# A change to a kernel

A Trainium2 kernel in raw Bass. Each change is traced through the code before it is run; then its result is given, and at the end why.

## The inputs

The reference program's inputs, by name, type and shape:

~~~text
x: float32 [32, 128, 32, 32]
L0_conv_gamma: float32 [128]
L0_conv_beta: float32 [128]
L0_conv_w_in: float32 [256, 128]
L0_conv_b_in: float32 [256]
L0_conv_w_ih: float32 [512, 256]
L0_conv_b_ih: float32 [512]
L0_conv_w_hh: float32 [512, 512]
L0_conv_b_hh: float32 [512]
L0_conv_w_out: float32 [128, 512]
L0_conv_b_out: float32 [128]
L1_attn_Wq: float32 [128, 128]
L1_attn_bq: float32 [128]
L1_attn_Wk: float32 [128, 128]
L1_attn_bk: float32 [128]
L1_attn_Wv: float32 [128, 128]
L1_attn_bv: float32 [128]
L1_attn_Wo: float32 [128, 128]
L1_attn_bo: float32 [128]
L1_attn_Ws: float32 [128, 1]
L1_attn_bs: float32 [1]
L1_ffn_gate_w: float32 [64, 128]
L1_ffn_gate_b: float32 [64]
L1_ffn_weight1: float32 [64, 129, 512]
L1_ffn_weight2: float32 [64, 513, 128]
~~~

## The kernel

This version passes the check below. Parts that the changes do not touch are left out, as marked.

~~~python
from contextlib import ExitStack
import concourse.bass as bass
from concourse import mybir
from concourse.alu_op_type import AluOpType as ALU
F32 = mybir.dt.float32
F16 = mybir.dt.float16
I32 = mybir.dt.int32
ACT = mybir.ActivationFunctionType
AX_X = mybir.AxisListType.X
B, C, L = 32, 128, 1024
GROUPS = 32
RIN, RH = 256, 512
KI, KH = RIN // 128, RH // 128
T = 8
NBLK = L // T
# ... lines 16 to 22 left out
LO_SCALE = 2.0 ** 12
NEG = -1.0e30
DECAY = 0.9048374180359595
SCALE = 1.0 / C ** 0.5
ACT_ID = ACT.Identity
class Chain:
    def __init__(self, eng, sem, base=0):
        self.eng, self.sem, self.base, self.n = eng, sem, base, 0
    def step(self, ins):
        self.n += 1
        ins.then_inc(self.sem, 1)
        self.eng.wait_ge(self.sem, self.base + self.n)
# ... lines 35 to 42 left out
    def sem(self, name):
        return self.ctx.enter_context(self.nc.semaphore(name))
def load_and_norm(nc, d, x_sb, scale_cb, shift_cb):
    NLOAD = 8
    PER = B // NLOAD
    with ExitStack() as ctx:
        st = Store(nc, ctx)
# ... lines 50 to 70 left out
        var_ready = st.sem("var_ready")
# ... lines 72 to 74 left out
        with nc.Block() as block:
# ... lines 76 to 90 left out
            def _(pool):
                nc.gpsimd.memset(half_neg[:], -0.5).then_inc(pow_ready, 1)
                pool.wait_ge(pow_ready, 1)
                pool.wait_ge(var_ready, 1)
                nc.gpsimd.tensor_tensor(gr[:], t2[:], half_neg[:], ALU.pow).then_inc(rstd_ready, 1)
                pool.wait_ge(var_ready, 2)
                nc.gpsimd.tensor_tensor(bn[:, 3:4], bn[:, 2:3], half_neg[:, 0:1], ALU.pow).then_inc(rstd_ready, 1)
            @block.vector
            def _(dve):
# ... lines 100 to 112 left out
                ch = Chain(dve, dve_step)
                v.tensor_copy(moments[:, 0, :], mv[:, :, 0]).then_inc(moments_ready, 1)
                ch.step(v.tensor_tensor(t1[:], mv[:, :, 0], mv[:, :, 0], ALU.mult))
                v.tensor_tensor(moments[:, 1, :], t1[:], mv[:, :, 1], ALU.add).then_inc(moments_ready, 1)
                dve.wait_ge(group_ready, 1)
                ch.step(v.tensor_copy(gn[:], ps_gn[:]))
                ch.step(v.tensor_tensor(t1[:], gn[:, 0, :], gn[:, 0, :], ALU.mult))
                ch.step(v.tensor_tensor(t1[:], gn[:, 1, :], t1[:], ALU.subtract))
                v.tensor_scalar(t2[:], t1[:], 1e-5, None, ALU.add).then_inc(var_ready, 1)
                dve.wait_ge(rstd_ready, 1)
                ch.step(v.tensor_tensor(t1[:], mv[:, :, 0], gn[:, 0, :], ALU.subtract))
                ch.step(v.tensor_tensor(vm[:], t1[:], gr[:], ALU.mult))
                ch.step(v.tensor_tensor(t1[:], gr[:], gr[:], ALU.mult))
                ch.step(v.tensor_tensor(t1[:], t1[:], mv[:, :, 1], ALU.mult))
                ch.step(v.tensor_reduce(bn[:, 0:1], vm[:], AX_X, ALU.add))
                ch.step(v.tensor_scalar(bn[:, 1:2], bn[:, 0:1], 1.0 / B, None, ALU.mult))
                ch.step(v.tensor_scalar(t2[:], vm[:], bn[:, 1:2], None, ALU.subtract))
                ch.step(v.tensor_tensor(t2[:], t2[:], t2[:], ALU.mult))
                ch.step(v.tensor_tensor(e2[:], t1[:], t2[:], ALU.add))
                ch.step(v.tensor_reduce(bn[:, 4:5], e2[:], AX_X, ALU.add))
                v.tensor_scalar(bn[:, 2:3], bn[:, 4:5], 1.0 / B, 1e-5, ALU.mult, ALU.add).then_inc(var_ready, 1)
                dve.wait_ge(rstd_ready, 2)
                dve.wait_ge(params_loaded, 48)
                ch.step(v.tensor_tensor(bn[:, 5:6], bn[:, 3:4], gamma[:], ALU.mult))
                ch.step(v.tensor_scalar(scale_cb[:], gr[:], bn[:, 5:6], None, ALU.mult))
                ch.step(v.tensor_tensor(t1[:], gn[:, 0, :], gr[:], ALU.mult))
                ch.step(v.tensor_scalar(t1[:], t1[:], bn[:, 1:2], bn[:, 5:6], ALU.add, ALU.mult))
                ch.step(v.tensor_scalar(shift_cb[:], t1[:], -1.0, beta[:, 0:1], ALU.mult, ALU.add))
def rnn_layer(nc, d, x_sb, scale_cb, shift_cb, ln_r, ln_mr, spikes):
    with ExitStack() as ctx:
        st = Store(nc, ctx)
        w_in = st.sb("w_in", [C, RIN])
        w_ih = st.sb("w_ih", [128, KI, RH])
        xg_all = st.sb("xg_all", [128, 2, T, KH, B])
        w_hh = xg_all[:].rearrange("p a t k b -> p (a t k b)").rearrange("p (k m) -> p k m", k=KH)
        b_in = st.sb("b_in", [128, KI])
        b_ih = st.sb("b_ih", [128, KH])
        b_hh = st.sb("b_hh", [128, KH])
        b_g = st.sb("b_g", [128, KH])
        b_out = st.sb("b_out", [C, 1])
        stat_w = st.sb("stat_w", [C, 2, 32])
        ws = st.sb("ws", [C, 1])
        bs = st.sb("bs", [B, 1])
        mean_w = st.sb("mean_w", [C, C])
        w_abs = st.sb("w_abs", [128, 4, 2])
        w_scale = st.sb("w_scale", [128, 2, 2])
        w_hi = st.sb("w_hi", [128, KH, RH], F16)
        w_lo = st.sb("w_lo", [128, KH, RH], F16)
        w_hi_s = st.sb("w_hi_s", [128, KH, RH], F16)
        o_hi = st.sb("o_hi", [128, KH, C], F16)
        o_lo = st.sb("o_lo", [128, KH, C], F16)
        o_hi_s = st.sb("o_hi_s", [128, KH, C], F16)
        ws_c = st.sb("ws_c", [C, 1])
        h_hi = [st.sb(f"h_hi{p}", [128, KH, T, B], F16) for p in range(2)]
        h_lo = [st.sb(f"h_lo{p}", [128, KH, T, B], F16) for p in range(2)]
        h = [st.sb(f"h_{s}", [128, 2, B]) for s in "ab"]
        hi4 = [st.sb(f"hi4_{s}", [128, 2, B], F16) for s in "ab"]
        xg = [xg_all[:, p] for p in range(2)]
        pre = [[st.sb(f"pre{s}{i}", [128, 2, B]) for i in range(2)] for s in "ab"]
        xn = st.sb("xn", [C, T, B])
        xn_s = st.sb("xn_s", [C, T, B])
        tz = st.sb("tz", [128, KI, T * B])
        w_out = tz[:].rearrange("p k n -> p (k n)").rearrange("p (k m) -> p k m", k=KH)
        inp = st.sb("inp", [128, KI, T * B])
        yb = st.sb("yb", [C, T, B])
        y = st.sb("y", [C, T, B])
        ysq = st.sb("ysq", [C, T, B])
        rows = st.sb("rows", [96, B, T])
        sm = st.sb("sm", [B, 3, T])
        ln_t = st.sb("ln_t", [B, 5, T])
        one8 = st.sb("one8", [B, T])
        cur = [st.sb(f"cur{p}", [B, T]) for p in range(2)]
        half_neg = st.sb("half_neg2", [B, T])
        mem = st.sb("mem", [B, 1])
        memp = st.sb("memp", [B, T])
        ps_h = [[st.ps(f"ps_h{s}{i}", [128, 512]) for i in range(2)] for s in "ab"]
        ps_xg = [st.ps(f"ps_xg{i}", [128, 2, T * B]) for i in range(2)]
        ps_z = st.ps("ps_z", [128, KI, T * B])
        ps_y = st.ps("ps_y", [128, 512])
        loaded = st.sem("rnn_loaded")
        setup = st.sem("rnn_setup")
        mean_ready = st.sem("mean_ready")
        psum_ready = [st.sem(f"psum_ready_{s}") for s in "ab"]
        pre_ready = [st.sem(f"pre_ready_{s}") for s in "ab"]
        hi_ready = [st.sem(f"hi_ready_{s}") for s in "ab"]
        h_ready = [st.sem(f"h_ready_{s}") for s in "ab"]
        hi4_ready = [st.sem(f"hi4_ready_{s}") for s in "ab"]
        lo_ready = [st.sem(f"lo_ready_{s}") for s in "ab"]
        w_step = st.sem("w_step")
        w_max = st.sem("w_max")
        rows_ready = st.sem("rows_ready")
        rows_moved = st.sem("rows_moved")
        xn_step = st.sem("xn_step")
        xn_ready = st.sem("xn_ready")
        z_ready = st.sem("z_ready")
        tz_ready = st.sem("tz_ready")
        inp_ready = st.sem("inp_ready")
        xgp_ready = st.sem("xgp_ready")
        xg_ready = st.sem("xg_ready")
        yp_ready = st.sem("yp_ready")
        yb_ready = st.sem("yb_ready")
        y_ready = st.sem("y_ready")
# ... lines 215 to 226 stand in the diff
            return x_sb[:, :, bass.ds(g * T, T)].rearrange("c b l -> c l b")
        with nc.Block() as block:
            @block.sync
            def _(sp):
                for dst, name in ((w_in, "L0_conv_w_in"), (w_ih, "L0_conv_w_ih"),
                                  (b_in, "L0_conv_b_in"), (b_ih, "L0_conv_b_ih"),
                                  (b_hh, "L0_conv_b_hh"), (b_out, "L0_conv_b_out"), (ws, "L1_attn_Ws"),
                                  (mean_w, "c_mean")):
                    sp.dma_start(dst[:], d[name]).then_inc(loaded, 16)
                sp.dma_start(w_hh, d["L0_conv_w_hh"]).then_inc(loaded, 16)
                sp.dma_start(w_out, d["L0_conv_w_out"]).then_inc(loaded, 16)
                sp.dma_start(bs[:], d["L1_attn_bs"].partition_broadcast(B)).then_inc(loaded, 16)
                def move(g):
                    sp.wait_ge(rows_ready, g + 1)
                    if not isinstance(g, int) or g > 0:
                        sp.wait_ge(cur_ready, g)
                    for i in range(3):
                        sp.dma_start(sm[:, i, :], rows[32 * i:32 * i + 1, :, :]
                                     ).then_inc(rows_moved, 16)
                move(0)
                with sp.Fori(1, NBLK) as g:
                    move(g)
                sp.wait_ge(rows_moved, 48 * NBLK)
            def pe_inproj(pe, g):
                pe.wait_ge(xn_ready, g + 1)
                if not isinstance(g, int) or g > 0:
                    pe.wait_ge(inp_ready, g)
                for m in range(KI):
                    last = nc.tensor.matmul(ps_z[:, m, :], w_in[:, m * 128:(m + 1) * 128],
                                            xn[:].rearrange("c t b -> c (t b)"), start=(m == 0), stop=True,
                                            skip_group_check=True)
                last.then_inc(z_ready, 1)
            def pe_xgate(pe, g, m):
                if m == 0:
                    pe.wait_ge(inp_ready, g + 1)
                if m % 2 == 0 and (not isinstance(g, int) or g > 0):
                    pe.wait_ge(xg_ready, 2 * g - 1 + m // 2)
                for k in range(KI):
                    last = nc.tensor.matmul(ps_xg[m // 2][:, m % 2, :], w_ih[:, k, m * 128:(m + 1) * 128],
                                            inp[:, k, :], start=(m % 2 == 0 and k == 0), stop=(k == KI - 1),
                                            skip_group_check=True)
                if m % 2 == 1:
                    last.then_inc(xgp_ready, 1)
            def pe_yproj(pe, g, p, half):
                if half == 0 and after(g):
                    pe.wait_ge(rows_ready, g)
                for k in (2 * half, 2 * half + 1):
                    for n, (w, hx) in enumerate(((o_hi, h_hi), (o_lo, h_hi), (o_hi_s, h_lo))):
                        last = nc.tensor.matmul(ps_y[:, 0:T * B], w[:, k, :],
                                                hx[p][:, k].rearrange("q t b -> q (t b)"),
                                                start=(k == 0 and n == 0), stop=(k == KH - 1 and n == 2),
                                                skip_group_check=True)
                if half == 1:
                    last.then_inc(yp_ready, 1)
            def pe_stats(pe, g):
                pe.wait_ge(y_ready, g + 1)
                for i in range(2):
                    nc.tensor.matmul(ps_y[32 * i:32 * i + 32, 0:T * B], stat_w[:, i, :],
                                     y[:].rearrange("c t b -> c (t b)"), start=True, stop=True)
                pe.wait_ge(ysq_ready, g + 1)
                nc.tensor.matmul(ps_y[64:96, 0:T * B], stat_w[:, 0, :], ysq[:].rearrange("c t b -> c (t b)"),
                                 start=True, stop=True).then_inc(stp_ready, 1)
            def pe_block(pe, g, p, ahead1=True, ahead2=True, behind=True):
                for s in range(T):
                    i = s % 2
                    q, r = (p, s - 1) if s else (1 - p, T - 1)
                    def mm(half, ks, w, hx, first=False, last=False):
                        for k in ks:
                            for m in (2 * half, 2 * half + 1):
                                ins = nc.tensor.matmul(ps_h[half][i][:, (m % 2) * B:(m % 2 + 1) * B],
                                                       w[:, k, m * 128:(m + 1) * 128], hx[q][:, k, r, :],
                                                       start=(first and k == 0 and m % 2 == 0), stop=last,
                                                       skip_group_check=True)
                        if last:
                            ins.then_inc(psum_ready[half], 1)
                    lo_chunks, hi_chunks = (0, 1), (2, 3)
                    pe.wait_ge(hi_ready[0], g * T + s + 1)
                    for half in range(2):
                        mm(half, lo_chunks, w_hi, h_hi, first=True)
                        mm(half, lo_chunks, w_lo, h_hi)
                    pe.wait_ge(hi_ready[1], g * T + s + 1)
                    mm(0, hi_chunks, w_hi, h_hi)
                    mm(0, hi_chunks, w_lo, h_hi)
                    pe.wait_ge(lo_ready[0], g * T + s + 1)
                    mm(0, lo_chunks, w_hi_s, h_lo)
                    mm(1, lo_chunks, w_hi_s, h_lo)
                    pe.wait_ge(lo_ready[1], g * T + s + 1)
                    mm(0, hi_chunks, w_hi_s, h_lo, last=True)
                    mm(1, hi_chunks, w_hi, h_hi)
                    mm(1, hi_chunks, w_lo, h_hi)
                    mm(1, hi_chunks, w_hi_s, h_lo, last=True)
                    if s in (0, 1) and behind:
                        pe_yproj(pe, g - 1, 1 - p, s)
                    if s in (2, 3, 5, 6) and ahead1:
                        pe_xgate(pe, g + 1, (2, 3, 5, 6).index(s))
                    if s == 4 and behind:
                        pe_stats(pe, g - 1)
                    if s == 7 and ahead2:
                        pe_inproj(pe, g + 2)
            def act_z(act, g):
                act.wait_ge(z_ready, g + 1)
                if not isinstance(g, int) or g > 0:
                    act.wait_ge(inp_ready, g)
                for m in range(KI):
                    last = nc.scalar.activation(tz[:, m, :], ps_z[:, m, :], ACT.Tanh, bias=b_in[:, m:m + 1])
                last.then_inc(tz_ready, 1)
            def act_xg(act, g, p, half):
                act.wait_ge(xgp_ready, 2 * g + half + 1)
                for m in (2 * half, 2 * half + 1):
                    last = nc.scalar.activation(xg[p][:, :, m, :],
                                                ps_xg[half][:, m % 2, :].rearrange("q (t b) -> q t b", b=B),
                                                ACT_ID, bias=b_g[:, m:m + 1])
                last.then_inc(xg_ready, 1)
            def act_rows(act, g):
                act.wait_ge(stp_ready, g + 1)
                if not isinstance(g, int) or g > 0:
                    act.wait_ge(rows_moved, 48 * g)
                nc.scalar.copy(rows[:].rearrange("q b t -> q t b"),
                               ps_y[0:96, 0:T * B].rearrange("q (t b) -> q t b", b=B)).then_inc(rows_ready, 1)
            def act_y(act, g):
                act.wait_ge(yp_ready, g + 1)
                if after(g):
                    act.wait_ge(y_ready, g)
                nc.scalar.activation(yb[:], ps_y[:, 0:T * B].rearrange("c (t b) -> c t b", b=B), ACT_ID,
                                     bias=b_out[:, 0:1], scale=w_scale[:, 1, 1:2]).then_inc(yb_ready, 1)
            def act_block(act, g, p, ahead1=True, ahead2=True, behind=True):
                for s in range(T):
                    for half in range(2):
                        act.wait_ge(pre_ready[half], g * T + s + 1)
                        nc.scalar.activation(h_hi[p][:, 2 * half:2 * half + 2, s, :], pre[half][s % 2][:],
                                             ACT.Tanh).then_inc(hi_ready[half], 1)
                        nc.scalar.activation(h[half][:], pre[half][s % 2][:], ACT.Tanh).then_inc(h_ready[half], 1)
                    if s == 1 and behind:
                        act_y(act, g - 1)
                    if s == 3 and ahead1:
                        act_xg(act, g + 1, 1 - p, 0)
                    if s == 4 and behind:
                        act_rows(act, g - 1)
                    if s == 6 and ahead1:
                        act_xg(act, g + 1, 1 - p, 1)
                    if s == 7 and ahead2:
                        act_z(act, g + 2)
            def dve_inp(dve, g, m):
                if m == 0:
                    dve.wait_ge(tz_ready, g + 1)
                    if after(g):
                        dve.wait_ge(xgp_ready, 2 * g)
                ins = nc.vector.scalar_tensor_tensor(inp[:, m, :], ps_z[:, m, :], b_in[:, m:m + 1], tz[:, m, :],
# ... lines 375 to 399 stand in the diff
                    for half in range(2):
                        dve.wait_ge(psum_ready[half], g * T + s + 1)
                        nc.vector.scalar_tensor_tensor(
# ... lines 403 to 423 stand in the diff
                nc.gpsimd.tensor_tensor(xn_s[:], tokens(g), scale_cb[:].unsqueeze(1).to_broadcast([C, T, B]),
                                        ALU.mult).then_inc(xn_step, 1)
                pool.wait_ge(xn_step, g + 1)
                nc.gpsimd.tensor_tensor(xn[:], xn_s[:], shift_cb[:].unsqueeze(1).to_broadcast([C, T, B]),
                                        ALU.add).then_inc(xn_ready, 1)
            def pool_y(pool, g):
                pool.wait_ge(yb_ready, g + 1)
                if after(g):
                    pool.wait_ge(stp_ready, g)
                nc.gpsimd.tensor_tensor(y[:], yb[:], tokens(g), ALU.add).then_inc(y_ready, 1)
                pool.wait_ge(y_ready, g + 1)
# ... lines 435 to 450 stand in the diff
                if ahead2:
                    pool_xn(pool, g + 2)
                if behind:
                    pool_y(pool, g - 1)
                    pool_ln(pool, g - 1, 1 - p, behind2)
            FRONT, TAIL = 4, 2
            def run(eng, one):
                for g in range(FRONT):
                    one(eng, g, g % 2)
                with eng.Fori(0, (NBLK - FRONT - TAIL) // 2) as it:
                    for q in range(2):
                        one(eng, it * 2 + (FRONT + q), q)
                for g in range(NBLK - TAIL, NBLK):
                    one(eng, g, g % 2)
            def near(g, lo=0, hi=NBLK):
                return not isinstance(g, int) or lo <= g < hi
            @block.tensor
            def _(pe):
                pe.wait_ge(loaded, 16 * NLOADS)
                nc.tensor.matmul(ps_y[:, 0:1], mean_w[:], ws[:]).then_inc(mean_ready, 1)
                pe.wait_ge(setup, SETUP)
                pe_inproj(pe, 0)
                for m in range(KH):
                    pe_xgate(pe, 0, m)
                pe_inproj(pe, 1)
                run(pe, lambda e, g, p: pe_block(e, g, p, near(g + 1), near(g + 2), near(g - 1)))
                for half in range(2):
                    pe.wait_ge(lo_ready[half], L + 1)
                pe_yproj(pe, NBLK - 1, 1, 0)
                pe_yproj(pe, NBLK - 1, 1, 1)
                pe_stats(pe, NBLK - 1)
            @block.scalar
            def _(act):
                act.wait_ge(loaded, 16 * NLOADS)
                act.wait_ge(setup, SETUP)
                act_z(act, 0)
                act_xg(act, 0, 0, 0)
                act_xg(act, 0, 0, 1)
                act_z(act, 1)
                run(act, lambda e, g, p: act_block(e, g, p, near(g + 1), near(g + 2), near(g - 1)))
                act_y(act, NBLK - 1)
                act_rows(act, NBLK - 1)
            @block.vector
            def _(dve):
                v = nc.vector
                dve.wait_ge(loaded, 16 * NLOADS)
                v.tensor_reduce(w_abs[:, 0, 0:1], w_hh.rearrange("p k m -> p (k m)"), AX_X, ALU.max,
                                apply_absolute_value=True)
                v.tensor_reduce(w_abs[:, 0, 1:2], w_out.rearrange("p k m -> p (k m)"), AX_X, ALU.max,
                                apply_absolute_value=True).then_inc(w_max, 1)
                v.memset(mem[:], 0.0).then_inc(setup, 1)
                v.memset(half_neg[:], -0.5).then_inc(setup, 1)
                v.memset(one8[:], 1.0).then_inc(setup, 1)
                v.tensor_tensor(b_g[:], b_ih[:], b_hh[:], ALU.add).then_inc(setup, 1)
                for half in range(2):
                    ks = slice(2 * half, 2 * half + 2)
                    v.memset(h_hi[1][:, ks, T - 1, :], 0.0).then_inc(hi_ready[half], 1)
                    v.memset(h_lo[1][:, ks, T - 1, :], 0.0).then_inc(lo_ready[half], 1)
                dve.wait_ge(w_max, 2)
                ch = Chain(dve, w_step)
                ch.step(v.tensor_scalar(w_abs[:, 3, :], w_abs[:, 1, :], 1e-30, None, ALU.max))
                ch.step(v.tensor_scalar(w_abs[:, 2, :].bitcast(I32), w_abs[:, 3, :].bitcast(I32), 0x7F800000, None,
                                        ALU.bitwise_and))
                ch.step(v.reciprocal(w_abs[:, 3, :], w_abs[:, 2, :]))
                ch.step(v.tensor_scalar(w_scale[:, 0, :], w_abs[:, 3, :], W_TOP, None, ALU.mult))
                v.tensor_scalar(w_scale[:, 1, :], w_abs[:, 2, :], 1.0 / W_TOP, None, ALU.mult).then_inc(setup, 1)
                for i, (w, hi, lo, hi_s) in enumerate(((w_hh, w_hi, w_lo, w_hi_s), (w_out, o_hi, o_lo, o_hi_s))):
                    scale = w_scale[:, 0, i:i + 1]
                    ch.step(v.tensor_scalar(hi[:], w, scale, None, ALU.mult))
                    v.scalar_tensor_tensor(lo[:], w, scale, hi[:], ALU.mult, ALU.subtract).then_inc(setup, 1)
                    v.tensor_scalar(hi_s[:], hi[:], 1.0 / LO_SCALE, None, ALU.mult).then_inc(setup, 1)
                dve.wait_ge(mean_ready, 1)
                ch.step(v.tensor_tensor(ws_c[:], ws[:], ps_y[:, 0:1], ALU.subtract))
                v.memset(stat_w[:, 0, :], 1.0 / C).then_inc(setup, 1)
                v.tensor_copy(stat_w[:, 1, :], ws_c[:].to_broadcast([C, 32])).then_inc(setup, 1)
                dve.wait_ge(setup, SETUP)
# ... lines 527 to 537 stand in the diff
                nc.gpsimd.partition_all_reduce(w_abs[:, 1, :], w_abs[:, 0, :], 128, bass.bass_isa.ReduceOp.max
                                               ).then_inc(w_max, 1)
                pool.wait_ge(setup, SETUP)
                pool.wait_ge(loaded, 16 * NLOADS)
                pool_xn(pool, 0)
                pool_xn(pool, 1)
                run(pool, lambda e, g, p: pool_block(e, g, p, near(g + 2), near(g - 1), near(g - 2)))
                pool_y(pool, NBLK - 1)
                pool_ln(pool, NBLK - 1, 1)
def after(g, n=1):
    return not isinstance(g, int) or g >= n
def apart(eng, sem):
    eng.sem_inc(sem, 1)
def pipelined(eng, count, front, tail, one):
    for i in range(front):
        one(i, i // 2, i % 2)
    with eng.Fori(0, (count - front - tail) // 2) as it:
        for p in range(2):
            one(it * 2 + (front + p), it + front // 2, p)
    for i in range(count - tail, count):
        one(i, i // 2, i % 2)
def build_mask(nc, d, spikes, ln_r, ln_mr, mask, wvo, bvo):
    with ExitStack() as ctx:
        st = Store(nc, ctx)
        ones = st.sb("ones", [B, Q])
        key_bias = st.sb("key_bias", [Q, L])
        local_bias = st.sb("local_bias", [Q, L])
        tri = st.sb("tri", [Q, 2 * Q])
        wv_t = st.sb("wv_t", [C, C])
        wo = st.sb("wo", [C, C])
        bv = st.sb("bv", [C, 1])
        bv_cols = st.sb("bv_cols", [C, C])
        ps_n = st.ps("ps_n", [Q, 2, 512])
        ps_w = st.ps("ps_w", [C, 2, 512])
        loaded = st.sem("mask_loaded")
        ready = st.sem("mask_inputs_ready")
        counted = st.sem("counted")
        step = st.sem("mask_step")
        saved = st.sem("ln_saved")
        with nc.Block() as block:
            @block.sync
            def _(sp):
                for dst, name in ((tri, "c_tri"), (wv_t, "L1_attn_Wv"), (wo, "L1_attn_Wo"), (bv, "L1_attn_bv")):
                    sp.dma_start(dst[:], d[name]).then_inc(loaded, 16)
                sp.dma_start(d["s_ln"][0], ln_r[:]).then_inc(saved, 16)
                sp.dma_start(d["s_ln"][1], ln_mr[:]).then_inc(saved, 16)
                sp.wait_ge(saved, 32)
            @block.tensor
            def _(pe):
                pe.wait_ge(ready, 1)
                for h in range(2):
                    last = nc.tensor.matmul(ps_n[:, h, :], ones[:], spikes[:, h * 512:(h + 1) * 512])
                last.then_inc(counted, 1)
                pe.wait_ge(loaded, 64)
                nc.tensor.matmul(ps_w[:, 0, 0:C], wv_t[:], wo[:])
                pe.wait_ge(ready, 2)
                nc.tensor.matmul(ps_w[:, 1, 0:C], bv_cols[:], wo[:]).then_inc(counted, 1)
            @block.vector
            def _(dve):
                v = nc.vector
                v.memset(ones[:], 1.0).then_inc(ready, 1)
                dve.wait_ge(loaded, 64)
                v.tensor_copy(bv_cols[:], bv[:, 0:1].to_broadcast([C, C])).then_inc(ready, 1)
                dve.wait_ge(counted, 1)
                ch = Chain(dve, step)
                ch.step(v.tensor_scalar(key_bias[:], ps_n[:].rearrange("p a b -> p (a b)"), 0.5, NEG,
                                        ALU.is_lt, ALU.mult))
                ch.step(v.tensor_copy(local_bias[:], key_bias[:]))
                ch.step(v.memset(local_bias[:].rearrange("p (a b) -> p a b", b=STRIDE)[:, :, 0], NEG))
                ch.step(v.memset(local_bias[:, 0:FIRST], NEG))
                for i in range(NQ):
                    lo = 0 if i else Q
                    v.tensor_tensor(mask[:, i, lo:2 * Q], tri[:, lo:2 * Q],
                                    local_bias[:, (i - 1) * Q + lo:(i + 1) * Q], ALU.add)
                    v.tensor_copy(mask[:, i, 2 * Q:2 * Q + FIRST], key_bias[:, 0:FIRST])
                    v.tensor_copy(mask[:, i, 2 * Q + FIRST:],
                                  key_bias[:].rearrange("p (a b) -> p a b", b=STRIDE)[:, 1:, 0])
                dve.wait_ge(counted, 2)
                v.tensor_copy(wvo[:], ps_w[:, 0, 0:C])
                v.tensor_copy(bvo[:], ps_w[:, 1, 0:C])
def attention(nc, d, x_sb, mask, wvo, bvo):
    NK = 2 * Q + NG
    LAG_T, LAG_V = 2, 3
    with ExitStack() as ctx:
        st = Store(nc, ctx)
# ... lines 623 to 664 left out
        with nc.Block() as block:
# ... lines 666 to 797 left out
            def dve_ln(dve, b):
# ... lines 799 to 801 left out
                nc.vector.tensor_tensor(xr[:], xb(b), r_b[:], ALU.mult).then_inc(xr_ready, 1)
            def dve_values(dve, b, p, piece):
                dve.wait_ge(proj_done, 7 * b + 5 + piece)
                if piece < 2:
                    nc.vector.tensor_tensor(vt[p][:, 4 * piece:4 * piece + 4, :],
                                            ps_p[piece][:].rearrange("q (i c) -> q i c", c=C),
                                            bvo[:].unsqueeze(1).to_broadcast([Q, 4, C]), ALU.add
                                            ).then_inc(v_evac, 1)
                else:
                    nc.vector.tensor_tensor(vg[p][:], ps_p[0][0:NG, 0:C], bvo[0:NG, :], ALU.add).then_inc(v_evac, 1)
            def dve_mask(dve, b, p, i):
# ... lines 813 to 818 left out
                nc.vector.tensor_tensor_reduce(pr[i % 4][:, lo:NK], ps_s[i % 2][:, lo:NK], mask[:, i, lo:NK], 1.0,
                                               -3.0e38, ALU.add, ALU.max, mx[:, c:c + 1]).then_inc(masked, 1)
                dve.wait_ge(masked, n + 1)
                nc.vector.tensor_scalar(nm[:, c:c + 1], mx[:, c:c + 1], -SCALE, None, ALU.mult).then_inc(nm_ready, 1)
            def dve_norm(dve, b, p, i):
# ... lines 824 to 826 left out
                ch = Chain(dve, norm_step, n * 2)
                ch.step(nc.vector.reciprocal(rden[:, c:c + 1], den[:, c:c + 1]))
                ch.step(nc.vector.scalar_tensor_tensor(rv[:, c:c + 1], mx[:, c:c + 1], NEG / 2, rden[:, c:c + 1],
                                                       ALU.is_gt, ALU.mult))
                nc.vector.tensor_scalar(pr[i % 4][:, lo:NK], pr[i % 4][:, lo:NK], rv[:, c:c + 1], None, ALU.mult
                                        ).then_inc(p_ready, 1)
            def dve_out(dve, b, h):
                dve.wait_ge(pv_done, b * NQ + 4 * h + 4)
                xs = xb(b)[:, h * 512:(h + 1) * 512]
                nc.vector.scalar_tensor_tensor(xs, ps_o[h][:], bo[:, 0:1], xs, ALU.add, ALU.add).then_inc(o_added, 1)
# ... lines 837 to 863 left out
            def _(pool):
                def prepare(b, p):
# ... lines 866 to 868 left out
                    nc.gpsimd.tensor_tensor(ln[:], xr[:], mr_b[:], ALU.subtract).then_inc(ln_ready, 1)
# ... lines 870 to 895 left out
def route(nc, d, x_sb, pooled):
    NP = B // 2
    GONE = -3.0e38
    with ExitStack() as ctx:
        st = Store(nc, ctx)
# ... lines 901 to 910 left out
        ln_t = st.sb("ln_ch", [C, L])
# ... lines 912 to 949 left out
        with nc.Block() as block:
# ... lines 951 to 980 left out
            def pe_logits(pe, b, half, p):
                if p == 0 and after(half):
                    pe.wait_ge(lg_ready, half)
                for h in range(2):
                    pe.wait_ge(lnt_ready, 2 * b + 1 + h)
                    last = nc.tensor.matmul(ps_l[h][E * p:E * p + E, :], gate_w[:], ln_t[:, h * 512:(h + 1) * 512])
# ... lines 987 to 1023 left out
            def dve_stats(dve, b):
# ... lines 1025 to 1032 left out
                nc.vector.tensor_scalar(ve[:], mv[:, :, 1], 1e-5, None, ALU.add).then_inc(ve_ready, 1)
            def dve_norm(dve, b, p4):
                dve.wait_ge(rs_ready, b + 1)
                for h in range(2):
                    for i in range(4 * h, 4 * h + 4):
                        last = nc.vector.tensor_scalar(ln[p4][:, i, :], ps_t[h][:, (i % 4) * C:(i % 4 + 1) * C],
                                                       mv[:, i, 0:1], rs[:, i:i + 1], ALU.subtract, ALU.mult)
# ... lines 1040 to 1049 left out
            def dve_weights(dve, j):
# ... lines 1051 to 1053 left out
                nc.vector.scalar_tensor_tensor(wt[:], wt[:], GONE, ex[:], ALU.is_equal, ALU.mult
# ... lines 1055 to 1076 left out
            def act_lnt(act, b):
                for h in range(2):
# ... lines 1079 to 1081 left out
                    nc.scalar.copy(ln_t[:, h * 512:(h + 1) * 512], ps_u[h][:]).then_inc(lnt_ready, 1)
# ... lines 1083 to 1158 left out
        st = Store(nc, ctx)
# ... lines 1160 to 1273 left out
def combine(nc, d, x_sb, out):
    NP = B // 2
    with ExitStack() as ctx:
        st = Store(nc, ctx)
# ... lines 1278 to 1284 left out
        with nc.Block() as block:
# ... lines 1286 to 1308 left out
            def _(dve):
                def one(j, half, jp):
                    for q in range(2):
                        for h in range(2):
# ... lines 1313 to 1315 left out
                            nc.vector.tensor_tensor(xs, ps[4 * jp + k][:], xs, ALU.add).then_inc(added, 1)
# ... lines 1317 to 1326 left out
        st = Store(nc, ctx)
# ... lines 1328 to 1355 left out
    ch = np.arange(C)
# ... lines 1357 to 1401 left out
~~~

## The check

Each version is built for the chip and then run in the instruction-level simulator with its race detector on. The run must end, and the outputs must be finite and agree with the reference within bounds. A version can fail by a data race, a semaphore race, a deadlock, NaN or inf, wrong values, a read of memory that it has not written, or a refusal by the build. The simulator fills memory that was never written with NaN and refuses most reads of bytes that still belong to an earlier tile.

## Change 1, to the kernel above

~~~diff
--- before.py
+++ after.py
@@ -215,12 +215,12 @@
         ysq_ready = st.sem("ysq_ready")
         y_stored = st.sem("y_stored")
         stp_ready = st.sem("stp_ready")
+        var_ready = st.sem("var_ready")
         sm_ready = st.sem("sm_ready")
-        var_step = st.sem("var_step")
         ln_step = st.sem("ln_step")
         cur_ready = st.sem("cur_ready")
-        lif_step = st.sem("lif_step")
-        spk_ready = st.sem("spk_ready")
+        memp_ready = st.sem("memp_ready")
+        mem_ready = st.sem("mem_ready")
         NLOADS = 11
         SETUP = 11
         def tokens(g):
@@ -375,25 +375,24 @@
                                                      ALU.add, ALU.subtract)
                 if m == KI - 1:
                     ins.then_inc(inp_ready, 1)
-            def dve_var(dve, g):
-                dve.wait_ge(rows_moved, 48 * g + 48)
-                ch = Chain(dve, var_step, g * 2)
-                ch.step(nc.vector.tensor_tensor(ln_t[:, 0, :], sm[:, 0, :], sm[:, 0, :], ALU.mult))
-                ch.step(nc.vector.tensor_tensor(ln_t[:, 1, :], sm[:, 2, :], ln_t[:, 0, :], ALU.subtract))
+            def dve_guard(dve, g):
+                dve.wait_ge(var_ready, g + 1)
                 nc.vector.tensor_scalar(ln_t[:, 2, :], ln_t[:, 1, :], 0.0, 1e-5, ALU.max, ALU.add
                                         ).then_inc(sm_ready, 1)
-            def dve_lif(dve, g, p, s):
+            def dve_decay(dve, g, p, s):
                 if s == 0:
                     dve.wait_ge(cur_ready, g + 1)
-                ch = Chain(dve, lif_step, (g * T + s) * 2)
-                ch.step(nc.vector.scalar_tensor_tensor(memp[:, s:s + 1], mem[:], DECAY, cur[p][:, s:s + 1],
-                                                       ALU.mult, ALU.add))
-                ch.step(nc.vector.scalar_tensor_tensor(mem[:], memp[:, s:s + 1], 1.0, memp[:, s:s + 1],
-                                                       ALU.is_lt, ALU.mult))
+                if s or after(g):
+                    dve.wait_ge(mem_ready, g * (T + 1) + s)
+                nc.vector.scalar_tensor_tensor(memp[:, s:s + 1], mem[:], DECAY, cur[p][:, s:s + 1], ALU.mult, ALU.add
+                                               ).then_inc(memp_ready, 1)
+            def dve_reset(dve, g, s):
+                dve.wait_ge(memp_ready, g * T + s + 1)
+                nc.vector.scalar_tensor_tensor(mem[:], memp[:, s:s + 1], 1.0, memp[:, s:s + 1],
+                                               ALU.is_lt, ALU.mult).then_inc(mem_ready, 1)
                 if s == T - 1:
                     nc.vector.tensor_scalar(spikes[:, bass.ds(g * T, T)], memp[:], 1.0, None, ALU.is_ge
-                                            ).then_inc(spk_ready, 1)
-                    dve.wait_ge(spk_ready, g + 1)
+                                            ).then_inc(mem_ready, 1)
             def dve_block(dve, g, p, ahead1=True, behind=True, behind2=True):
                 dve.wait_ge(xg_ready, 2 * g + 2)
                 for s in range(T):
@@ -403,21 +402,25 @@
                             pre[half][s % 2][:].rearrange("q m b -> q (m b)"), ps_h[half][s % 2][:, 0:2 * B],
                             w_scale[:, 1, 0:1], xg[p][:, s, 2 * half:2 * half + 2, :].rearrange("q m b -> q (m b)"),
                             ALU.mult, ALU.add).then_inc(pre_ready[half], 1)
+                    dve.wait_ge(hi_ready[1], g * T + s + 2)
                     for half in range(2):
-                        ks = slice(2 * half, 2 * half + 2)
-                        dve.wait_ge(hi_ready[half], g * T + s + 2)
-                        nc.vector.tensor_scalar(hi4[half][:], h_hi[p][:, ks, s, :], LO_SCALE, None, ALU.mult
-                                                ).then_inc(hi4_ready[half], 1)
-                        dve.wait_ge(h_ready[half], g * T + s + 1)
+                        if half == 1:
+                            dve.wait_ge(h_ready[1], g * T + s + 1)
+                        nc.vector.tensor_scalar(hi4[half][:], h_hi[p][:, 2 * half:2 * half + 2, s, :], LO_SCALE, None,
+                                                ALU.mult).then_inc(hi4_ready[half], 1)
+                    for half in range(2):
                         dve.wait_ge(hi4_ready[half], g * T + s + 1)
-                        nc.vector.scalar_tensor_tensor(h_lo[p][:, ks, s, :], h[half][:], LO_SCALE, hi4[half][:],
-                                                       ALU.mult, ALU.subtract).then_inc(lo_ready[half], 1)
+                        nc.vector.scalar_tensor_tensor(h_lo[p][:, 2 * half:2 * half + 2, s, :], h[half][:], LO_SCALE,
+                                                       hi4[half][:], ALU.mult, ALU.subtract
+                                                       ).then_inc(lo_ready[half], 1)
+                    if behind2:
+                        dve_decay(dve, g - 2, p, s)
                     if s in (0, 1) and ahead1:
                         dve_inp(dve, g + 1, s)
+                    if s == T - 1 and behind:
+                        dve_guard(dve, g - 1)
                     if behind2:
-                        dve_lif(dve, g - 2, p, s)
-                    if s == 7 and behind:
-                        dve_var(dve, g - 1)
+                        dve_reset(dve, g - 2, s)
             def pool_xn(pool, g):
                 if not isinstance(g, int) or g > 0:
                     pool.wait_ge(z_ready, g)
@@ -435,16 +438,19 @@
                 nc.gpsimd.tensor_tensor(ysq[:], y[:], y[:], ALU.mult).then_inc(ysq_ready, 1)
                 nc.gpsimd.tensor_copy(tokens(g), y[:]).then_inc(y_stored, 1)
             def pool_ln(pool, g, p, free=True):
+                pool.wait_ge(rows_moved, 48 * g + 48)
+                mean, dot, square = sm[:, 0, :], sm[:, 1, :], sm[:, 2, :]
+                r = ln_t[:, 3, :]
+                ch = Chain(pool, ln_step, g * 3)
+                ch.step(nc.gpsimd.tensor_tensor(ln_t[:, 0, :], mean, mean, ALU.mult))
+                nc.gpsimd.tensor_tensor(ln_t[:, 1, :], square, ln_t[:, 0, :], ALU.subtract).then_inc(var_ready, 1)
                 pool.wait_ge(sm_ready, g + 1)
-                mean, dot = sm[:, 0, :], sm[:, 1, :]
-                r = ln_t[:, 3, :]
-                ch = Chain(pool, ln_step, g * 2)
                 ch.step(nc.gpsimd.tensor_tensor(r, ln_t[:, 2, :], half_neg[:], ALU.pow))
                 nc.gpsimd.tensor_tensor(ln_r[:, bass.ds(g * T, T)], r, one8[:], ALU.mult)
                 nc.gpsimd.tensor_tensor(ln_mr[:, bass.ds(g * T, T)], mean, r, ALU.mult)
                 ch.step(nc.gpsimd.tensor_tensor(ln_t[:, 4, :], dot, r, ALU.mult))
                 if free:
-                    pool.wait_ge(spk_ready, g - 1)
+                    pool.wait_ge(mem_ready, (g - 1) * (T + 1))
                 nc.gpsimd.tensor_tensor(cur[p][:], ln_t[:, 4, :], bs[:, 0:1].to_broadcast([B, T]), ALU.add
                                         ).then_inc(cur_ready, 1)
             def pool_block(pool, g, p, ahead2=True, behind=True, behind2=True):
@@ -527,11 +533,11 @@
                 dve_inp(dve, 0, 0)
                 dve_inp(dve, 0, 1)
                 run(dve, lambda e, g, p: dve_block(e, g, p, near(g + 1), near(g - 1), near(g - 2)))
-                for s in range(T):
-                    dve_lif(dve, NBLK - 2, 0, s)
-                dve_var(dve, NBLK - 1)
-                for s in range(T):
-                    dve_lif(dve, NBLK - 1, 1, s)
+                dve_guard(dve, NBLK - 1)
+                for g in (NBLK - 2, NBLK - 1):
+                    for s in range(T):
+                        dve_decay(dve, g, g % 2, s)
+                        dve_reset(dve, g, s)
             @block.gpsimd
             def _(pool):
                 pool.wait_ge(w_max, 1)
~~~

### Trace

1. Inventory of the hunks, in order.
- Semaphores: `var_step`, `lif_step`, `spk_ready` go; `var_ready`, `memp_ready`, `mem_ready` come. The count is unchanged.
- `dve_var` becomes `dve_guard`, which reads `ln_t[:, 1]` and writes `ln_t[:, 2]`.
- `dve_lif` splits into `dve_decay` (writes `memp`) and `dve_reset` (writes `mem`, `spikes`).
- `dve_block`: one wait on `hi_ready[1]` and one on `h_ready[1]` replace four waits; the two `hi4` ops precede the two `h_lo` ops; decay, inp, guard and reset are reordered.
- `pool_ln` takes over the mean square and subtract (`ln_t[:, 0]`, `ln_t[:, 1]`), uses three chain steps, and waits on `mem_ready`.
- Epilogue of the vector engine: guard 127 first, then decay and reset for 126 and 127.

2. Name `var_ready`. `load_and_norm` also makes `st.sem("var_ready")`, but inside `with ExitStack() as ctx`, which closes before `rnn_layer` opens its own. The helper is `self.ctx.enter_context(self.nc.semaphore(name))`, so the first is released. Inside `rnn_layer` each new Python name is assigned before use. Whether the builder objects to a repeated label is not shown, so nothing rests on it.

3. Counts of `mem_ready`. Each block gives 8 resets and 1 spike op: 9 = T + 1. Decay waits `g * (T + 1) + s`.
- g=0, s=0: no wait; `mem` comes from the memset counted in `setup`, and the vector engine waits `SETUP`.
- g=0, s=1: waits 1, the reset of s=0.
- g=1, s=0: waits 9, all resets and the spike op of block 0.
- g=60, s=3: waits 543 = 540 + 3.
- g=127, s=7: waits 1150 = 1143 + 7.
Each wait equals all increments issued so far, by one engine, so no other increment can stand in for a missing one.

4. Does anything overwrite `memp` while the spike op reads it? That read was guarded by `dve.wait_ge(spk_ready, g + 1)`. The next write to `memp[:, 0]` is decay s=0 of g+1, which waits 9(g+1), and this includes the spike op. The spike op itself follows `dve.wait_ge(memp_ready, g * T + s + 1)` with s=7, i.e. 8g+8, so all eight columns are complete. `mem`: the reset waits for its decay, so the read of old `mem` is over, and the reset's own read of `memp` is ordered too.

5. `cur[p]`. `pool_ln` for g waits `(g - 1) * (T + 1)`. At g=2 it writes `cur[0]` and waits 9: block 0 is finished. At g=3 it waits 18. At g=1 the threshold is 0 and `cur[1]` has no earlier reader. At g=127 it waits 1134: block 125, the last user of `cur[1]`. Readers wait `cur_ready` g+1 at s=0; parity agrees, since block g passes p for g-2.

6. The `ln_t` rows that change hands. The first chained step writes `ln_t[:, 0]`; base 3g with steps 1, 2, 3 matches mult, pow, dot. The subtract raises `var_ready`, and the guard waits g+1. May the pool overwrite `ln_t[:, 1]` under the guard? Its next write comes after `pool.wait_ge(sm_ready, g + 1)` of the former block. May the guard overwrite `ln_t[:, 2]` under the pow? The guard of g+1 needs `var_ready` g+2, issued after the chained pow of g. All ordered.

7. `sm`. The pool now waits `rows_moved` 48g+48 itself. That is the full count for three DMAs per block, and the move for g+1 cannot add early because it waits `cur_ready` g+1. For the overwrite by that move: the mean square is chained, the subtract precedes the `sm_ready` handshake, and the dot product is chained before `cur`. The `ln_mr` product has no semaphore, but the later dot step waits for completion on every core. The Trainium skill's GPSIMD reference says each core takes its instructions one after another and completion is a join of eight, so the earlier product is over. `ln_t[:, 4]` is reused only after `rows_moved`, which follows `cur_ready`.

8. Removed waits on `hi_ready[0]` and `h_ready[0]`. ACT issues h_hi half 0, h half 0, h_hi half 1, h half 1. Can `hi_ready[1]` reach gT+s+2 with half 0 unfinished? FIFO issue alone would not settle completion. The same-engine dependence in printed lines is `act_z`: only `last.then_inc(tz_ready, 1)` covers both halves, and `dve_inp` m=0 reads `tz[:, 0]`; step 9 looks for more support.

9. The page on PSUM calls the ScalarE queue strict FIFO, and the activation page describes one pipeline with one element per cycle at the same per-element rate for every function. Half 0's two Tanh activations pass the same pipe before half 1's, all into SBUF, so their results precede the half 1 completion. `h[0]` is read after `h_ready[1]` as well, a still later event. The memset supplies count 1, hence +2 for `hi_ready` and +1 for `h_ready`.

10. Overwrites in that loop. `hi4[half]` at s+1 follows `psum_ready`, whose matmuls waited both `lo_ready` counts, so the `h_lo` reads of s are over. ACT rewrites `h[half]` after `pre_ready`, which follows the same `psum_ready`. `pre[half][s % 2]` is rewritten two steps on, after `h_ready[1]`. The `hi4` to `h_lo` read keeps its `hi4_ready` wait.

11. Deadlock. Could waiting for half 1 before `hi4[0]` close a cycle? Both `pre` ops are issued before it, and ACT needs only those. PE waits `hi_ready[1]` before `lo_ready[0]` anyway.
The guard for g-1 at s=7 needs `var_ready` g: the pool after `rows_moved`, from ACT's rows at s=4 and PE stats at s=4. None of these needs reset s=7. The pool's subtract comes before its `mem_ready` wait, and the previous `pool_ln` needs only 9(g-3), done in vector block g-2.
Decay s=0 in block g waits `cur_ready` g-1; its guard ran in vector block g-1, before. Moving decay ahead of `dve_inp(g + 1)` is harmless, since `pool_ln(g - 2)` needs PE and ACT only through block g-1.
Epilogue: guard 127 waits 128, reached through `act_y`, `pool_y`, PE stats and rows, with `lo_ready` L+1 = 1025 already given. `pool_ln(126)` needs guard 126 from block 127 and count 1125. No cycle.

12. Operands. GpSimd gets fp32 SBUF mult and subtract on [32, 8] slices, with no PSUM. `half_neg` is memset before `setup`. DVE ops keep their shapes. Register expressions 9g and 3g resemble the printed `48 * g`. The arithmetic and its order are unchanged: same square, subtract, max, decay and reset. The last spike op has no wait after it, as with the final copies to `wvo`, but the Block ends before `build_mask` reads.

13. Weighing. No fault was found. The riskiest access is the vector read of `h_hi` half 0 and `h[0]` without their own waits, closed by `dve.wait_ge(hi_ready[1], g * T + s + 2)` and `dve.wait_ge(h_ready[1], g * T + s + 1)` with ACT's order. The repeated semaphore label is a small remainder. The forecast is a pass.

Verdict before the run: it passes the check (chance of passing: 87 in 100).

### Result

The version passed the check.

## Why change 1 passed

A near version failed with a data race:

~~~text
RaceCondition: Single-core race (core 0)
WRITE(memp) without proper synchronization with prior op READ(memp) which is DVE instruction #8812, but this WRITE is only synchronized with DVE instructions through #8811.
Prior Instruction I-5899 : DVE TensorScalarPtr out=[dt.float32@spikes_set+1000:[[1024, 32], [1, 8]]] in=[dt.float32@memp_set:[[8, 32], [1, 8]], 1] op0=AluOpType.is_ge reverse0=False op1=AluOpType.bypass reverse1=False apply_transpose=False is_tensor_scalar_addr=False is_scalar_tensor_tensor=False is_tensor_tensor_scan=False negate_second_output=False  update:S[spk_ready]++1
[cut]
~~~

From that version to this one:

~~~diff
--- before.py
+++ after.py
@@ -222,5 +222,4 @@
         memp_ready = st.sem("memp_ready")
         mem_ready = st.sem("mem_ready")
-        spk_ready = st.sem("spk_ready")
         NLOADS = 11
         SETUP = 11
@@ -385,5 +384,5 @@
                     dve.wait_ge(cur_ready, g + 1)
                 if s or after(g):
-                    dve.wait_ge(mem_ready, g * T + s)
+                    dve.wait_ge(mem_ready, g * (T + 1) + s)
                 nc.vector.scalar_tensor_tensor(memp[:, s:s + 1], mem[:], DECAY, cur[p][:, s:s + 1], ALU.mult, ALU.add
                                                ).then_inc(memp_ready, 1)
@@ -394,5 +393,5 @@
                 if s == T - 1:
                     nc.vector.tensor_scalar(spikes[:, bass.ds(g * T, T)], memp[:], 1.0, None, ALU.is_ge
-                                            ).then_inc(spk_ready, 1)
+                                            ).then_inc(mem_ready, 1)
             def dve_block(dve, g, p, ahead1=True, behind=True, behind2=True):
                 dve.wait_ge(xg_ready, 2 * g + 2)
@@ -452,5 +451,5 @@
                 ch.step(nc.gpsimd.tensor_tensor(ln_t[:, 4, :], dot, r, ALU.mult))
                 if free:
-                    pool.wait_ge(spk_ready, g - 1)
+                    pool.wait_ge(mem_ready, (g - 1) * (T + 1))
                 nc.gpsimd.tensor_tensor(cur[p][:], ln_t[:, 4, :], bs[:, 0:1].to_broadcast([B, T]), ALU.add
                                         ).then_inc(cur_ready, 1)
~~~

The easiest break was the reuse of `memp`. The kernel before the change held the vector engine after the spike op with `dve.wait_ge(spk_ready, g + 1)`; the change removes that line.

The near version waited `g * T + s` on `mem_ready` and let the spike op raise `spk_ready`, on which only the pool waited. At g=1, s=0 the count 8 covers eight resets but not the spike op. The message names the prior read, instruction #8812, `is_ge` on all eight columns of `memp`, raising `spk_ready`. The unsynchronized write is ordered only through #8811, likely the last reset. The write is not printed; it is likely the next block's decay at s=0.

The passing version puts the spike op's increment on `mem_ready`, and `dve.wait_ge(mem_ready, g * (T + 1) + s)` asks for 9 at that point. Each wait equals every increment issued so far, so none can be missing. The pool's `(g - 1) * (T + 1)` follows the same count: 9 at g=2, 1134 at g=127.

That the read of `memp` must be known complete before this later write on the same engine comes from the message. The Trainium skill's VectorE page shows that same-engine order alone does not protect a read after a write.

The trace in hindsight. The forecast was right. Step 4 decided it: it asked whether `memp` could be overwritten under the spike read and closed it with the count 9(g+1), exactly where the near version raced. Step 3's counts recompute: 540 + 3 = 543 and 1143 + 7 = 1150.



The result settles two open doubts for the checker: the repeated label `var_ready` in step 2, where the helper's surroundings are left out, and the dropped half 0 waits in steps 8 and 9. Step 9 inferred completion order from ScalarE's strict FIFO queue and shared pipe; how the chip behaves there was not run.

To carry over: when a wait after an op is removed and later waits are meant to cover it, check that an increment of the op, or of a later compute op of the same engine, stands behind those waits, either on the semaphore they use or through another engine that waited for it before raising theirs, and that the counts include that increment, here on `mem_ready` with a per-block stride of T + 1 and not T.
